# A change to a kernel

A Trainium2 kernel in raw Bass. Each change is traced through the code before it is run; then its result is given, and at the end why.

## The inputs

From the reference program:

~~~python
kernel_name = 'mk_adj_preln_d2_adj_r2_2010b6'
_drawn_inputs = setup_inputs
def setup_inputs(seed: int=0):
    np.random.seed(seed)
    _w = jnp.asarray
    def _rec_inputs():
        import jax
        import jax.numpy as jnp
        _gk = jax.random.key(seed)
        x = -0.000929 + 1 * jax.random.normal(jax.random.fold_in(_gk, 1), (8192, 64), jnp.float32)
        _a = jax.random.bernoulli(jax.random.fold_in(_gk, 2), 0.000244141, (8192, 8192))
        _a = jnp.logical_or(_a, jnp.swapaxes(_a, -1, -2))
        _a = jnp.logical_or(_a, jnp.eye(8192, dtype=bool))
        _af = _a.astype(jnp.float32)
        _af = _af * jax.random.uniform(jax.random.fold_in(_gk, 3), (8192, 8192), jnp.float32, 0.05, 1)
        adj = _af
        return (x, adj)
    x, adj = _rec_inputs()
    def _L0_gnn_setup():
        import jax, jax.numpy as jnp
        import numpy as np
        P_DROP = 0.1
        key = jax.random.key(seed)
        k1, k2, k3 = jax.random.split(key, 3)
        N, D = (8192, 64)
        x = jax.random.normal(k1, (N, D), dtype=jnp.float32)
        adj = jax.random.uniform(k2, (N, N), dtype=jnp.float32)
        u = jax.random.uniform(k3, (N, D), dtype=jnp.float32)
        return {'x': x, 'adj': adj, 'u': u}
    _L0_gnn_all = _L0_gnn_setup()
    _L0_gnn_in = {k: v for k, v in _L0_gnn_all.items() if k in ('u',)}
    del _L0_gnn_all
    def _L1_gnn_setup():
        import jax, jax.numpy as jnp
        import numpy as np
        N = 8192
        F_IN = 64
        F_OUT = 64
        key = jax.random.key(seed)
        k1, k2, k3 = jax.random.split(key, 3)
        inp = jax.random.normal(k1, (N, F_IN), dtype=jnp.float32)
        adj = jax.random.uniform(k2, (N, N), dtype=jnp.float32)
        limit = np.sqrt(6.0 / (F_IN + F_OUT)).astype(np.float32)
        W = jax.random.uniform(k3, (F_IN, F_OUT), dtype=jnp.float32, minval=-limit, maxval=limit)
        b = jnp.zeros((F_OUT,), dtype=jnp.float32)
        return {'input': inp, 'adj': adj, 'W': W, 'b': b}
    _L1_gnn_all = _L1_gnn_setup()
    _L1_gnn_in = {k: v for k, v in _L1_gnn_all.items() if k in ('W', 'b')}
    del _L1_gnn_all
    return {'x': x, 'adj': adj, 'L0_gnn_u': _L0_gnn_in['u'], 'L1_gnn_W': _L1_gnn_in['W'], 'L1_gnn_b': _L1_gnn_in['b']}
def setup_inputs(seed=0):
    import zlib
    import numpy as np
    out = dict(_drawn_inputs(seed))
    spreads = {'L1_gnn_b': (0.0, 0.1)}
    factors = {}
    for name, (base, spread) in spreads.items():
        noise = np.random.default_rng([zlib.crc32(name.encode()), seed]).standard_normal(out[name].shape)
        drawn = base * np.exp(spread * noise) if base else spread * noise
        out[name] = jnp.asarray(drawn.astype(out[name].dtype))
    for name, factor in factors.items():
        out[name] = (out[name] * factor).astype(out[name].dtype)
    return out
~~~

## The kernel

This version passes the check below. Lines that stand in the diff are not repeated here, as marked.

~~~python
import concourse.bass as bass
from concourse import mybir
from contextlib import ExitStack
P = 128
N = 8192
D = 64
BLK = 512
BLOCKS = N // BLK
# ... lines 9 to 31 stand in the diff
EPS = 1e-05
# ... lines 33 to 39 stand in the diff
        self.kind, self.i = kind, i
def stays(i, k):
# ... lines 42 to 57 stand in the diff
        def unevenness(n):
            after = [(a + b) / max(1, w) for a, b, w in zip(done, work(left[n][0]), whole)]
            behind = max((1 - len(q) / s for q, s in zip(left, sizes) if q), default=0) - (1 - len(left[n]) / sizes[n])
            return 20 * (max(after) - min(after)) - behind
        choice = min((n for n, q in enumerate(left) if q and (n < 2 or len(merged) >= lead or not any(left[:2]))),
                     key=unevenness)
        batch = left[choice].pop(0)
        done = [a + b for a, b in zip(done, work(batch))]
        merged.append(batch)
    return [t for batch in merged for t in batch]
def order_of_units():
    units, row_end = [], {}
    seen = set()
    behind = []
    for s in range(BLOCKS + 1):
        split, whole, last = [], [], []
        if s < BLOCKS:
# ... lines 75 to 82 stand in the diff
            if s == BLOCKS or i % EVERY == s % EVERY:
                ks = [k for k in range(i + BAND + 1, s) if (i, k) not in seen]
                seen.update((i, k) for k in ks)
                again.append([Unit("two", i, k) for k in ks])
                for t in again[-1]:
                    t.batch = s
        kept = [[Unit("two", i, s - 1)] for i in range(max(0, s - 1 - BAND), s)] if s else []
        half = len(again) // 2
        second = kept[:1] + again[:half] + kept[1:2] + again[half:] + kept[2:]
        second = [q for q in second if q]
        if s == BLOCKS:
            second.sort(key=lambda batch: -len(batch))
            early = second[:EARLY_SUMS]
            units += [t for batch in behind for t in batch]
            units += [t for batch in early for t in batch[:-1]] + [batch[-1] for batch in early]
            units += [t for batch in second[EARLY_SUMS:] for t in batch]
            break
        now = second[:-1] if len(second) > 3 else second
        units += first
        for batch in behind:
            units += batch
        units += evenly([[[t] for t in split], [[t] for t in whole], now], max(0, LEAD - len(first)))
        units += last
        behind = second[len(now):]
        row_end[s] = max(n for n, t in enumerate(units) if t.i == s and t.kind != "two")
    return units, row_end
def plan():
    units, row_end = order_of_units()
    where = {}
    loads, sums = [], []
    last_use = {}
    for n, u in enumerate(units):
        u.n = n
        last_use[(u.i, u.k), u.kind == "two" and not stays(u.i, u.k)] = n
    for n, u in enumerate(units):
        again = u.kind == "two" and not stays(u.i, u.k)
        kept = u.kind == "two" and not again
# ... lines 120 to 126 stand in the diff
    free = [-1] * (SLOTS - SCRATCH_SLOTS) + [BLOCKS] * SCRATCH_SLOTS
    holder = [None] * SLOTS
    uses = [0] * SLOTS
    for load in loads:
        slot = min(range(SLOTS), key=lambda q: free[q])
        load["slot"], load["before"] = slot, holder[slot]
# ... lines 133 to 152 stand in the diff
            open_sums[key] = Sum(*key[:2])
            open_sums[key].first = u.n
            sums.append(open_sums[key])
        u.sum = open_sums[key]
# ... lines 157 to 169 stand in the diff
        taken = r["taken"] = max(taken, r["at"] + (2 if r["row"] in (None, BLOCKS - 1) else CHAIN))
    copies = 0
    for n, r in enumerate(results):
        r["index"] = n
        for q in sorted(r["sums"], key=lambda q: q.last):
            q.copy = copies
            q.result = n
            copies += 1
    bank_free = [(-1, None)] * SUM_BANKS
    for q in sorted(sums, key=lambda q: q.first):
        bank = min(range(SUM_BANKS), key=lambda b: bank_free[b][0])
        q.bank, q.before = bank, bank_free[bank][1]
        assert bank_free[bank][0] < q.first, "more open sums than banks"
# ... lines 183 to 207 stand in the diff
        fold_w = sb("fold_w", [P, D])
        pair_w = sb("pair_w", [P, 2 * D])
        bias = sb("bias", [P, D])
        eps = sb("eps", [P, 1])
        total = sb("total", [P, N // P])
        square = sb("square", [P, N // P])
        dev = sb("dev", [P, N // P])
        total2 = sb("total2", [P, TILES])
        square2 = sb("square2", [P, TILES])
        dev2 = sb("dev2", [P, TILES])
        centred2 = sb("centred2", [P, TILES, D])
        squares2 = sb("squares2", [P, TILES, D])
        scratch = blocks[:, SLOTS - SCRATCH_SLOTS:SLOTS, :].rearrange("p s n -> p (s n)")
        u_sb = scratch[:, 0:N // P * D].rearrange("p (t d) -> p t d", d=D)
        centred = scratch[:, N // P * D:2 * N // P * D].rearrange("p (t d) -> p t d", d=D)
        x_squares = sums_sb[:, :, :].rearrange("p b (t d) -> p b t d", d=D)
        banks = ctx.enter_context(nc.psum_tensor("banks", [P, SUM_BANKS, BLK], f32))
        row_banks = ctx.enter_context(nc.psum_tensor("row_banks", [P, ROW_BANKS, BLK], f32))
        block_arrived = [sem(f"block_arrived{n}") for n in range(SLOTS)]
        x_arrived = [sem(f"x_arrived{n}") for n in range(len(GROUPS))]
        u_arrived = [sem(f"u_arrived{n}") for n in range(len(GROUPS))]
        weights_arrived = sem("weights_arrived")
        cleared = sem("cleared")
        constants = sem("constants")
        x_step = sem("x_step")
        warm = sem("warm")
        x_centred = sem("x_centred")
        x_squared = sem("x_squared")
        x_summed = sem("x_summed")
        x_dev = sem("x_dev")
        x_scale = sem("x_scale")
# ... lines 239 to 250 stand in the diff
        h2_step = sem("h2_step")
# ... lines 252 to 273 stand in the diff
        def _(sp):
            t = slice(0, GROUPS[0][1] * TILES)
            sp.dma_start(rows[:, t, :], x[:, t, :]).then_inc(x_arrived[0], 16)
            sp.dma_start(u_sb[:, t, :], u[:, t, :]).then_inc(u_arrived[0], 16)
# ... lines 278 to 291 stand in the diff
            order = sorted(range(BLOCKS), key=lambda i: last_result_of[i])
            for i in order:
                sp.wait_ge(result_used, last_result_of[i] + 1)
                sp.dma_start(out[:, tiles_of(i), :], rows[:, tiles_of(i), :]).then_inc(stored, 16)
            sp.wait_ge(stored, 16 * BLOCKS)
        @block.gpsimd
        def _(pool):
            nc.gpsimd.memset(eps[:, :], EPS).then_inc(cleared, 1)
            nc.gpsimd.memset(fold[:, :], 0.0).then_inc(cleared, 1)
            nc.gpsimd.memset(pair_w[:, :], 0.0).then_inc(cleared, 1)
            pool.wait_ge(cleared, 3)
            nc.gpsimd.affine_select(out=fold[:, :], in_=fold[:, :], compare_op=ALU.not_equal, fill=1.0,
                                    base=0, pattern=[[-1, D]], channel_multiplier=1).then_inc(cleared, 1)
            nc.gpsimd.affine_select(out=pair_w[:, 0:D], in_=pair_w[:, 0:D], compare_op=ALU.not_equal, fill=1.0,
                                    base=0, pattern=[[-1, D]], channel_multiplier=1).then_inc(cleared, 1)
            pool.wait_ge(cleared, 5)
            nc.gpsimd.affine_select(out=fold[:, :], in_=fold[:, :], compare_op=ALU.not_equal, fill=1.0,
                                    base=-D, pattern=[[-1, D]], channel_multiplier=1).then_inc(constants, 1)
            pool.dma_start(pair_w[D:P, D:2 * D], w).then_inc(weights_arrived, 16)
            pool.dma_start(fold_w[0:D, :], w).then_inc(weights_arrived, 16)
            pool.dma_start(fold_w[D:P, :], w).then_inc(weights_arrived, 16)
            pool.dma_start(bias[:, :], b.rearrange("(a n) -> a n", a=1).to_broadcast([P, D]))\
                .then_inc(weights_arrived, 16)
            for g, (k0, k1) in enumerate(GROUPS):
                t = slice(k0 * TILES, k1 * TILES)
                pool.wait_ge(u_arrived[g], 16)
                nc.gpsimd.tensor_scalar(u_sb[:, t, :], u_sb[:, t, :], DROP, 1.0 / (1.0 - DROP),
                                        ALU.is_ge, ALU.mult).then_inc(keep_ready, 1)
                pool.wait_ge(keep_ready, g + 1)
                pool.wait_ge(x_scale, g + 1)
                shape = [P, (k1 - k0) * TILES, D]
                nc.gpsimd.tensor_tensor(u_sb[:, t, :], u_sb[:, t, :], square[:, t].unsqueeze(2).to_broadcast(shape),
                                        ALU.mult).then_inc(keep_scaled, 1)
        @block.scalar
        def _(act):
            for g, (k0, k1) in list(enumerate(GROUPS))[1:]:
                t = slice(k0 * TILES, k1 * TILES)
                act.dma_start(rows[:, t, :], x[:, t, :]).then_inc(x_arrived[g], 16)
                act.dma_start(u_sb[:, t, :], u[:, t, :]).then_inc(u_arrived[g], 16)
            act.wait_ge(cleared, 1)
            def square_x(g):
                t = slice(GROUPS[g][0] * TILES, GROUPS[g][1] * TILES)
                act.wait_ge(x_centred, g + 1)
                n = t.stop - t.start
                nc.scalar.activation(x_squares[:, g % COPY_BUFS, 0:n, :], centred[:, t, :], ACT.Square)\
                    .then_inc(x_squared, 1)
            def deviation_x(g):
                t = slice(GROUPS[g][0] * TILES, GROUPS[g][1] * TILES)
# ... lines 340 to 400 stand in the diff
            def link(semaphore, instruction):
                steps[0] += 1
                instruction.then_inc(semaphore, 1)
                dve.wait_ge(semaphore, steps[0])
            def tiles_of_group(g):
                k0, k1 = GROUPS[g]
                return slice(k0 * TILES, k1 * TILES), [P, (k1 - k0) * TILES, D]
            def centre_x(g):
                t, shape = tiles_of_group(g)
                dve.wait_ge(x_arrived[g], 16)
                link(x_step, nc.vector.tensor_reduce(total[:, t], rows[:, t, :], AX.X, ALU.add))
                link(x_step, nc.vector.tensor_scalar(total[:, t], total[:, t], -1.0 / D, None, ALU.mult))
                nc.vector.tensor_tensor(centred[:, t, :], rows[:, t, :], total[:, t].unsqueeze(2).to_broadcast(shape),
                                        ALU.add).then_inc(x_centred, 1)
            def sum_squares_x(g):
                t, _ = tiles_of_group(g)
                dve.wait_ge(x_squared, g + 1)
                n = t.stop - t.start
                nc.vector.tensor_reduce(square[:, t], x_squares[:, g % COPY_BUFS, 0:n, :], AX.X, ALU.add)\
                    .then_inc(x_summed, 1)
            def scale_x(g):
                t, _ = tiles_of_group(g)
                dve.wait_ge(x_dev, g + 1)
                nc.vector.reciprocal(square[:, t], dev[:, t]).then_inc(x_scale, 1)
# ... lines 425 to 445 stand in the diff
                instruction.then_inc(h2_step, 1)
                dve.wait_ge(h2_step, h2_steps[0])
            def row_of_layer_1(r):
                s = r["row"]
                shape = [P, TILES, D]
                mine = rows[:, tiles_of(s), :]
                bank = row_banks[:, r["index"] % ROW_BANKS, :].rearrange("p (t e) -> p t e", e=2 * D)
                dve.wait_ge(result_ready, r["index"] + 1)
                link2(nc.vector.tensor_tensor(mine, mine, bank[:, :, 0:D], ALU.add))
                link2(nc.vector.tensor_reduce(total2[:, :], mine, AX.X, ALU.add))
                link2(nc.vector.tensor_scalar(total2[:, :], total2[:, :], -1.0 / D, None, ALU.mult))
                link2(nc.vector.tensor_tensor(centred2[:, :, :], mine, total2[:, :].unsqueeze(2).to_broadcast(shape),
                                              ALU.add))
                link2(nc.vector.tensor_tensor(squares2[:, :, :], centred2[:, :, :], centred2[:, :, :], ALU.mult))
                nc.vector.tensor_reduce(square2[:, :], squares2[:, :, :], AX.X, ALU.add).then_inc(h2_summed, 1)
                if s > 0:
                    link2(nc.vector.tensor_tensor(mine, mine, bank[:, :, D:2 * D], ALU.add))
                dve.wait_ge(weights_arrived, 64)
                nc.vector.tensor_tensor(mine, mine, bias[:, :].unsqueeze(1).to_broadcast(shape), ALU.add)\
# ... lines 465 to 486 stand in the diff
                dve.wait_ge(result_ready, r["index"] + 1)
                if r["index"] >= 1:
# ... lines 489 to 513 stand in the diff
                            row_of_layer_1(r)
                        else:
                            part_of_layer_2(r)
        @block.tensor
        def _(pe):
            def multiply(t):
                q = t.sum
                bank = banks[:, q.bank, :]
                first, last = t.n == q.first, t.n == q.last
# ... lines 523 to 564 stand in the diff
                    pe.wait_ge(cleared, 5)
                    pe.wait_ge(weights_arrived, 64)
                if r["index"] >= ROW_BANKS:
                    pe.wait_ge(result_used, r["index"] - ROW_BANKS + 1)
                for q in r["sums"]:
                    pe.wait_ge(sum_copied, q.copy + 1)
                bank = row_banks[:, r["index"] % ROW_BANKS, :]
                of = {q.kind: sums_sb[:, q.copy % COPY_BUFS, :] for q in r["sums"]}
                for j in range(TILES):
                    cols = slice(j * P, (j + 1) * P)
                    if r["row"] is None:
                        [only] = of.values()
                        done = nc.tensor.matmul(bank[:, j * D:(j + 1) * D], only[:, cols], fold_w[:, :],
                                                start=True, stop=True)
                    else:
# ... lines 580 to 588 stand in the diff
                done.then_inc(result_ready, 1)
            for t in units + [None] * 4:
                at = t.n if t else at + 1
                if t:
                    multiply(t)
                for r in results:
                    if r["at"] + 1 == at:
                        transpose_out(r)
GROUP_OF = {k: g for g, (k0, k1) in enumerate(GROUPS) for k in range(k0, k1)}
def kernel(x, adj, L0_gnn_u, L1_gnn_W, L1_gnn_b):
    import numpy as np
    import concourse.bacc as bacc
    from concourse.bass_utils import run_bass_kernel_spmd
    def by_partition(a):
        return np.ascontiguousarray(np.asarray(a).reshape(N // P, P, D).transpose(1, 0, 2))
    blocks = np.ascontiguousarray(
        np.asarray(adj).reshape(BLOCKS, BLK, BLOCKS, PARTS, PART_TILES, P).transpose(0, 2, 3, 5, 4, 1)
    ).reshape(BLOCKS * BLOCKS * PARTS, P, PART_TILES * BLK)
    arrays = {"x": by_partition(x), "adj": blocks, "u": by_partition(L0_gnn_u),
              "w": np.ascontiguousarray(L1_gnn_W), "b": np.ascontiguousarray(L1_gnn_b)}
    nc = bacc.Bacc("TRN2", target_bir_lowering=False, num_devices=1)
    args = [nc.dram_tensor(f"in_{name}", a.shape, mybir.dt.from_np(a.dtype), kind="ExternalInput").ap()
            for name, a in arrays.items()]
    out = nc.dram_tensor("out", (P, N // P, D), mybir.dt.float32, kind="ExternalOutput").ap()
    bass_gnn(nc, *args, out)
    r = run_bass_kernel_spmd(nc, [{f"in_{name}": a for name, a in arrays.items()}], core_ids=[0])
    return np.ascontiguousarray(r.results[0]["out"].transpose(1, 0, 2)).reshape(N, D)
~~~

## The check

Each version is built for the chip and then run in the instruction-level simulator with its race detector on. The run must end, and the outputs must be finite and agree with the reference within bounds. A version can fail by a data race, a semaphore race, a deadlock, NaN or inf, wrong values, a read of memory that it has not written, or a refusal by the build. The simulator fills memory that was never written with NaN and refuses most reads of bytes that still belong to an earlier tile.

## Change 1, to the kernel above

~~~diff
--- before.py
+++ after.py
@@ -9,23 +9,17 @@
 TILES = BLK // P
 PARTS = 2
 PART_TILES = TILES // PARTS
-BAND = 2
-WIDER_ROWS = 1
+BAND = 3
+WIDER_ROWS = 0
 EVERY = 3
 EARLY_SUMS = 4
-SLOTS = 24
-CHUNK_TILES = 1
-CHUNKS = TILES // CHUNK_TILES
-SPLIT_BUFS = 8
+SLOTS = 36
 COPY_BUFS = 3
-H2_BUFS = EVERY + 1
-PAIR_BUFS = 2
 SUM_BANKS = 6
 ROW_BANKS = 2
 CHAIN = 4
 LEAD = 4
 FIRST_WHOLE = 2
-SPLIT_AHEAD = 2
 GROUPS = [(0, 1), (1, 2)] + [(k, k + 2) for k in range(2, BLOCKS, 2)]
 SCRATCH_SLOTS = 8
 DROP = 0.1
@@ -33,7 +27,6 @@
 class Unit:
     def __init__(self, kind, i, k):
         self.kind = kind
-        self.unsplit = kind in ("plain", "both")
         self.i, self.k = i, k
 class Sum:
     def __init__(self, kind, i):
@@ -42,16 +35,15 @@
     return k <= i + BAND + (i < WIDER_ROWS)
 def evenly(queues, lead):
     def work(batch):
-        total = [0, 0, 0]
+        total = [0, 0]
         for t in batch:
-            total[0] += 16 if t.unsplit else 8
-            total[1] += 0 if t.unsplit else 11
-            total[2] += 0 if t.kind == "two" and stays(t.i, t.k) else 14
+            total[0] += 16 if t.kind == "both" else 8
+            total[1] += 0 if t.kind == "two" and stays(t.i, t.k) else 12
         if batch[0].kind == "two":
             total[0] += 3
         return total
     whole = [sum(w) for w in zip(*(work(b) for q in queues for b in q))]
-    done, merged = [0, 0, 0], []
+    done, merged = [0, 0], []
     left = [list(q) for q in queues]
     sizes = [len(q) for q in queues]
     while any(left):
@@ -75,8 +67,6 @@
             split = sorted((Unit("one", s, k) for k in range(s, BLOCKS)), key=lambda t: stays(s, t.k))
             whole = [Unit("both", s, k) for k in range(s)]
             whole, last = whole[:-1], whole[-1:]
-            if s == 0:
-                split = [Unit("plain" if k % 2 else "one", 0, k) for k in range(BLOCKS)]
         first, whole = whole[:FIRST_WHOLE], whole[FIRST_WHOLE:]
         again = []
         for i in range(s - BAND - 1):
@@ -120,7 +110,7 @@
         if kept:
             u.loads = where[u.i, u.k]
         else:
-            keep = u.kind in ("one", "plain") and stays(u.i, u.k)
+            keep = u.kind == "one" and stays(u.i, u.k)
             last = last_use[(u.i, u.k), False] if keep else n
             u.loads = where[u.i, u.k] = [{"i": u.i, "k": u.k, "part": part, "last": last} for part in range(PARTS)]
             loads += u.loads
@@ -133,20 +123,11 @@
         uses[slot] += 1
         load["arrived"] = 16 * uses[slot]
         load["scratch"] = slot >= SLOTS - SCRATCH_SLOTS and holder[slot] is None
-        last = load["last"] - (0 if units[load["last"]].unsplit else SPLIT_AHEAD)
-        holder[slot], free[slot] = load, last + load["part"] / PARTS
-    chunks = unsplits = 0
-    for u in units:
-        u.first_chunk = chunks
-        if u.unsplit:
-            unsplits += 1
-        else:
-            chunks += CHUNKS
-        u.chunks, u.unsplits = chunks, unsplits
+        holder[slot], free[slot] = load, load["last"] + load["part"] / PARTS
     open_sums = {}
     for u in units:
         if u.kind == "two":
-            key = ("band", u.i, 0) if u.k <= u.i + BAND else ("batch", u.i, u.batch)
+            key = ("band", u.i, (u.k - u.i) // 2) if u.k <= u.i + BAND else ("batch", u.i, u.batch)
         else:
             key = (u.kind, u.i, 0)
         if key not in open_sums:
@@ -157,13 +138,13 @@
         u.sum.last = u.n
     results = []
     for s in sums:
-        if s.kind in ("one", "plain", "both"):
+        if s.kind in ("one", "both"):
             s.at = row_end[s.i]
         else:
             s.at = s.last
     for s, at in row_end.items():
-        results.append({"at": at, "row": s, "sums": [q for q in sums if q.kind in ("one", "plain", "both") and q.i == s]})
-    results += [{"at": q.at, "row": None, "i": q.i, "sums": [q]} for q in sums if q.kind not in ("one", "plain", "both")]
+        results.append({"at": at, "row": s, "sums": [q for q in sums if q.kind in ("one", "both") and q.i == s]})
+    results += [{"at": q.at, "row": None, "i": q.i, "sums": [q]} for q in sums if q.kind not in ("one", "both")]
     results.sort(key=lambda r: r["at"])
     taken = 0
     for r in results:
@@ -183,25 +164,20 @@
         bank_free[bank] = (q.at, q)
     return units, loads, results
 def bass_gnn(nc, x, adj, u, w, b, out):
-    f32, f32r = mybir.dt.float32, mybir.dt.float32r
+    f32 = mybir.dt.float32
     ALU, ACT, AX = mybir.AluOpType, mybir.ActivationFunctionType, mybir.AxisListType
     units, loads, results = plan()
     last_result_of = {}
     for r in results:
         last_result_of[r["row"] if r["row"] is not None else r["i"]] = r["index"]
     copied = {q.copy: q for r in results for q in r["sums"]}
-    last_h2_use = {t.k: t for t in units if t.kind == "two"}
     with ExitStack() as ctx:
         def sb(name, shape, dt=f32):
             return ctx.enter_context(nc.sbuf_tensor(name, shape, dt))
         def sem(name):
             return ctx.enter_context(nc.semaphore(name))
         blocks = sb("blocks", [P, SLOTS, PART_TILES * BLK])
-        adj_hi = sb("adj_hi", [P, SPLIT_BUFS, CHUNK_TILES * BLK], f32r)
-        adj_lo = sb("adj_lo", [P, SPLIT_BUFS, CHUNK_TILES * BLK], f32r)
-        features = sb("features", [P, N // P, 2 * D], f32r)
-        pair = sb("pair", [P, PAIR_BUFS, TILES, 2 * D])
-        h2_split = sb("h2_split", [P, H2_BUFS, TILES, 2 * D], f32r)
+        features = sb("features", [P, N // P, 2 * D])
         rows = sb("rows", [P, N // P, D])
         sums_sb = sb("sums_sb", [P, COPY_BUFS, BLK])
         fold = sb("fold", [P, D])
@@ -239,12 +215,7 @@
         keep_ready = sem("keep_ready")
         keep_scaled = sem("keep_scaled")
         xd_ready = sem("xd_ready")
-        xd_hi_ready = sem("xd_hi_ready")
-        xd_split_ready = sem("xd_split_ready")
-        adj_hi_ready = sem("adj_hi_ready")
-        adj_lo_ready = sem("adj_lo_ready")
-        chunk_used = sem("chunk_used")
-        unsplit_used = sem("unsplit_used")
+        part_used = sem("part_used")
         sum_copied = sem("sum_copied")
         result_ready = sem("result_ready")
         result_used = sem("result_used")
@@ -252,22 +223,12 @@
         h2_summed = sem("h2_summed")
         h2_dev = sem("h2_dev")
         h2_ready = sem("h2_ready")
-        pair_ready = sem("pair_ready")
-        pair_arrived = sem("pair_arrived")
         stored = sem("stored")
         block = ctx.enter_context(nc.Block())
         def wait_sum_complete(eng, q):
-            t = units[q.last]
-            if t.unsplit:
-                eng.wait_ge(unsplit_used, PARTS * t.unsplits)
-            else:
-                eng.wait_ge(chunk_used, t.chunks)
+            eng.wait_ge(part_used, PARTS * (q.last + 1))
         def arrived(eng, load):
             eng.wait_ge(block_arrived[load["slot"]], load["arrived"])
-        def chunk_of(t, c):
-            load = t.loads[c * PARTS // CHUNKS]
-            at = c * CHUNK_TILES % PART_TILES * BLK
-            return load, blocks[:, load["slot"], at:at + CHUNK_TILES * BLK]
         def tiles_of(k):
             return slice(k * TILES, (k + 1) * TILES)
         @block.sync
@@ -278,14 +239,9 @@
             for load in loads:
                 before = load["before"]
                 if before is not None:
-                    t = units[before["last"]]
-                    if t.unsplit:
-                        sp.wait_ge(unsplit_used, PARTS * (t.unsplits - 1) + before["part"] + 1)
-                    else:
-                        sp.wait_ge(adj_lo_ready, t.first_chunk + (before["part"] + 1) * CHUNKS // PARTS)
+                    sp.wait_ge(part_used, PARTS * before["last"] + before["part"] + 1)
                 elif load["scratch"]:
-                    sp.wait_ge(xd_split_ready, len(GROUPS))
-                    sp.wait_ge(unsplit_used, PARTS * units[BLOCKS - 1].unsplits)
+                    sp.wait_ge(xd_ready, len(GROUPS))
                 sp.dma_start(blocks[:, load["slot"], :],
                              adj[(load["i"] * BLOCKS + load["k"]) * PARTS + load["part"], :, :])\
                     .then_inc(block_arrived[load["slot"]], 16)
@@ -340,61 +296,30 @@
                 act.wait_ge(x_summed, g + 1)
                 nc.scalar.activation(dev[:, t], square[:, t], ACT.Sqrt, bias=eps[:, 0:1], scale=1.0 / D)\
                     .then_inc(x_dev, 1)
-            def xd_hi(g):
-                t = slice(GROUPS[g][0] * TILES, GROUPS[g][1] * TILES)
-                act.wait_ge(xd_ready, g + 1)
-                nc.scalar.activation(features[:, t, 0:D], centred[:, t, :], ACT.Copy).then_inc(xd_hi_ready, 1)
-            def split(t, chunks=range(CHUNKS)):
-                for c in chunks:
-                    n = t.first_chunk + c
-                    load, chunk = chunk_of(t, c)
-                    arrived(act, load)
-                    if n >= SPLIT_BUFS:
-                        act.wait_ge(chunk_used, n - SPLIT_BUFS + 1)
-                    nc.scalar.activation(adj_hi[:, n % SPLIT_BUFS, :], chunk, ACT.Copy).then_inc(adj_hi_ready, 1)
             def copy_out(r):
                 for q in sorted(r["sums"], key=lambda q: q.copy):
                     wait_sum_complete(act, q)
                     if q.copy >= COPY_BUFS:
                         act.wait_ge(result_ready, copied[q.copy - COPY_BUFS].result + 1)
-                    height = D if q.kind == "plain" else P
-                    nc.scalar.activation(sums_sb[0:height, q.copy % COPY_BUFS, :], banks[0:height, q.bank, :], ACT.Copy)\
+                    nc.scalar.activation(sums_sb[:, q.copy % COPY_BUFS, :], banks[:, q.bank, :], ACT.Copy)\
                         .then_inc(sum_copied, 1)
-            def place_pair(s):
-                act.wait_ge(h2_ready, s + 1)
-                act.wait_ge(pair_ready, s + 1)
-                act.dma_start(features[:, tiles_of(s), :].bitcast(f32), pair[:, s % PAIR_BUFS, :, :])\
-                    .then_inc(pair_arrived, 16)
             def deviation(s):
                 act.wait_ge(h2_summed, s + 1)
                 nc.scalar.activation(dev2[:, :], square2[:, :], ACT.Sqrt, bias=eps[:, 0:1], scale=1.0 / D)\
                     .then_inc(h2_dev, 1)
             nc.scalar.activation(dev[:, 0:1], eps[:, 0:1], ACT.Sqrt).then_inc(warm, 1)
             act.wait_ge(warm, 1)
-            for g in range(len(GROUPS) + 1):
-                ahead = [t for t in units[:BLOCKS] if g and GROUP_OF[t.k] == g - 1 and not t.unsplit]
-                for t in ahead:
-                    split(t, range(CHUNKS // 2))
-                if g < len(GROUPS):
-                    square_x(g)
-                for t in ahead:
-                    split(t, range(CHUNKS // 2, CHUNKS))
-                if g < len(GROUPS):
-                    deviation_x(g)
-                if g:
-                    xd_hi(g - 1)
+            for g in range(len(GROUPS)):
+                square_x(g)
+                deviation_x(g)
             for t in units[BLOCKS:] + [None] * 4:
                 at = t.n if t else at + 1
-                if t and not t.unsplit:
-                    split(t)
                 for r in results:
                     if r["at"] + 1 == at:
                         copy_out(r)
                 for r in results:
                     if r["taken"] == at and r["row"] is not None:
                         deviation(r["row"])
-                    if r["taken"] + 2 == at and r["row"] is not None and r["row"] < BLOCKS - 1:
-                        place_pair(r["row"])
         @block.vector
         def _(dve):
             steps = [0]
@@ -425,21 +350,8 @@
             def drop_x(g):
                 t, _ = tiles_of_group(g)
                 dve.wait_ge(keep_scaled, g + 1)
-                nc.vector.scalar_tensor_tensor(out=centred[:, t, :], in0=centred[:, t, :], scalar=0.0,
+                nc.vector.scalar_tensor_tensor(out=features[:, t, 0:D], in0=centred[:, t, :], scalar=0.0,
                                                in1=u_sb[:, t, :], op0=ALU.max, op1=ALU.mult).then_inc(xd_ready, 1)
-            def xd_lo(g):
-                t, _ = tiles_of_group(g)
-                dve.wait_ge(xd_hi_ready, g + 1)
-                nc.vector.tensor_tensor(features[:, t, D:2 * D], centred[:, t, :], features[:, t, 0:D].bitcast(f32),
-                                        ALU.subtract).then_inc(xd_split_ready, 1)
-            def split(t, chunks=range(CHUNKS)):
-                for c in chunks:
-                    n = t.first_chunk + c
-                    dve.wait_ge(adj_hi_ready, n + 1)
-                    _, chunk = chunk_of(t, c)
-                    nc.vector.tensor_tensor(adj_lo[:, n % SPLIT_BUFS, :], chunk,
-                                            adj_hi[:, n % SPLIT_BUFS, :].bitcast(f32), ALU.subtract)\
-                        .then_inc(adj_lo_ready, 1)
             h2_steps = [0]
             def link2(instruction):
                 h2_steps[0] += 1
@@ -465,22 +377,10 @@
                     .then_inc(result_used, 1)
                 dve.wait_ge(h2_dev, s + 1)
                 link2(nc.vector.reciprocal(square2[:, :], dev2[:, :]))
-                h2 = pair[:, s % PAIR_BUFS, :, D:2 * D]
-                split_h2 = h2_split[:, s % H2_BUFS, :, :]
-                if s >= PAIR_BUFS:
-                    dve.wait_ge(pair_arrived, 16 * (s - PAIR_BUFS + 1))
-                link2(nc.vector.scalar_tensor_tensor(
-                    out=h2, in0=centred2[:, :, :], scalar=0.0,
-                    in1=square2[:, :].unsqueeze(2).to_broadcast(shape), op0=ALU.max, op1=ALU.mult))
-                if s >= H2_BUFS:
-                    dve.wait_ge(chunk_used, last_h2_use[s - H2_BUFS].chunks)
-                link2(nc.vector.tensor_copy(split_h2[:, :, 0:D], h2))
-                nc.vector.tensor_tensor(split_h2[:, :, D:2 * D], h2, split_h2[:, :, 0:D].bitcast(f32),
-                                        ALU.subtract).then_inc(h2_ready, 1)
-                if s < BLOCKS - 1:
-                    mine = features[:, tiles_of(s), :].bitcast(f32)
-                    nc.vector.tensor_tensor(pair[:, s % PAIR_BUFS, :, 0:D], mine[:, :, 0:D], mine[:, :, D:2 * D],
-                                            ALU.add).then_inc(pair_ready, 1)
+                nc.vector.scalar_tensor_tensor(
+                    out=features[:, tiles_of(s), D:2 * D], in0=centred2[:, :, :], scalar=0.0,
+                    in1=square2[:, :].unsqueeze(2).to_broadcast(shape), op0=ALU.max, op1=ALU.mult)\
+                    .then_inc(h2_ready, 1)
             def part_of_layer_2(r):
                 mine = rows[:, tiles_of(r["i"]), :]
                 bank = row_banks[:, r["index"] % ROW_BANKS, 0:TILES * D].rearrange("p (t d) -> p t d", d=D)
@@ -489,25 +389,16 @@
                     dve.wait_ge(result_used, r["index"])
                 nc.vector.tensor_tensor(mine, mine, bank, ALU.add).then_inc(result_used, 1)
             for g in range(len(GROUPS) + 1):
-                ahead = [t for t in units[:BLOCKS] if g and GROUP_OF[t.k] == g - 1 and not t.unsplit]
                 if g < len(GROUPS):
                     centre_x(g)
                 if g:
                     scale_x(g - 1)
-                for t in ahead:
-                    split(t, range(CHUNKS // 2))
                 if g < len(GROUPS):
                     sum_squares_x(g)
                 if g:
                     drop_x(g - 1)
-                for t in ahead:
-                    split(t, range(CHUNKS // 2, CHUNKS))
-                if g:
-                    xd_lo(g - 1)
             for t in units[BLOCKS:] + [None] * 4:
                 at = t.n if t else at + 1
-                if t and not t.unsplit:
-                    split(t)
                 for r in results:
                     if r["taken"] == at:
                         if r["row"] is not None:
@@ -523,42 +414,25 @@
                 if first and q.before is not None:
                     pe.wait_ge(sum_copied, q.before.copy + 1)
                 if t.kind == "one" and t.i == 0:
-                    pe.wait_ge(xd_split_ready, GROUP_OF[t.k] + 1)
-                if t.kind == "plain":
                     pe.wait_ge(xd_ready, GROUP_OF[t.k] + 1)
-                if t.kind == "two":
+                if t.kind in ("two", "both"):
                     pe.wait_ge(h2_ready, t.k + 1)
-                if t.unsplit:
+                for j in range(TILES):
+                    load, at = t.loads[j // PART_TILES], j % PART_TILES * BLK
+                    if j % PART_TILES == 0:
+                        arrived(pe, load)
+                    moving = blocks[:, load["slot"], at:at + BLK]
+                    k = t.k * TILES + j
                     if t.kind == "both":
-                        pe.wait_ge(pair_arrived, 16 * (t.k + 1))
-                    width = D if t.kind == "plain" else 2 * D
-                    for j in range(TILES):
-                        load, at = t.loads[j // PART_TILES], j % PART_TILES * BLK
-                        if j % PART_TILES == 0:
-                            arrived(pe, load)
-                        k = t.k * TILES + j
-                        weights = centred[:, k, :] if t.kind == "plain" else features[:, k, :].bitcast(f32)
-                        done = nc.tensor.matmul(bank[0:width, :], weights,
-                                                blocks[:, load["slot"], at:at + BLK],
+                        done = nc.tensor.matmul(bank, features[:, k, :], moving,
                                                 start=first and j == 0, stop=last and j == TILES - 1)
-                        if j % PART_TILES == PART_TILES - 1:
-                            done.then_inc(unsplit_used, 1)
-                    return
-                for c in range(CHUNKS):
-                    n = t.first_chunk + c
-                    pe.wait_ge(adj_lo_ready, n + 1)
-                    for jj in range(CHUNK_TILES):
-                        j = c * CHUNK_TILES + jj
-                        if t.kind == "one":
-                            weights = features[:, t.k * TILES + j, :]
-                        else:
-                            weights = h2_split[:, t.k % H2_BUFS, j, :]
-                        cols = slice(jj * BLK, (jj + 1) * BLK)
-                        nc.tensor.matmul(bank, weights, adj_hi[:, n % SPLIT_BUFS, cols],
-                                         start=first and j == 0, stop=False)
-                        done = nc.tensor.matmul(bank, weights, adj_lo[:, n % SPLIT_BUFS, cols],
-                                                start=False, stop=last and j == TILES - 1)
-                    done.then_inc(chunk_used, 1)
+                    else:
+                        half = j % 2 * D
+                        of = D if t.kind == "two" else 0
+                        done = nc.tensor.matmul(bank[half:half + D, :], features[:, k, of:of + D], moving,
+                                                start=first and j < 2, stop=last and j >= TILES - 2)
+                    if j % PART_TILES == PART_TILES - 1:
+                        done.then_inc(part_used, 1)
             def transpose_out(r):
                 if r["index"] == 0:
                     pe.wait_ge(constants, 1)
@@ -580,9 +454,6 @@
                         at = j * 2 * D
                         if "both" in of:
                             nc.tensor.matmul(bank[:, at:at + 2 * D], of["both"][:, cols], pair_w[:, :],
-                                             start=True, stop=False)
-                        if "plain" in of:
-                            nc.tensor.matmul(bank[:, at:at + D], of["plain"][0:D, cols], fold[0:D, :],
                                              start=True, stop=False)
                         done = nc.tensor.matmul(bank[:, at:at + D], of["one"][:, cols], fold[:, :],
                                                 start=len(of) == 1, stop=True)
~~~

### Trace

1. Hunks in order.
 - Constants: BAND 2→3, WIDER_ROWS 1→0, SLOTS 24→36; the chunk, pair and split counts go.
 - `Unit` and `evenly`: `unsplit` goes, and two work totals replace three.
 - Row 0 order: the "plain" override goes.
 - `plan`: `keep`, slot release at `last + part / PARTS`, band key `(u.k - u.i) // 2`, results without "plain".
 - Buffers: adj_hi, adj_lo, pair and h2_split go; features becomes f32.
 - Semaphores: `part_used` replaces chunk_used and unsplit_used; the split and pair ones go.
 - SP: slot waits. ACT: splitting and place_pair go, full-height copies. DVE: drop_x and h2 write features directly. PE: fp32 matmuls, halves of a bank for "one" and "two". transpose_out: "plain" goes.

2. Space, since 12 slots come in. blocks 36×4096 = 147456; features 64×128×4 = 32768; rows 16384; sums_sb 6144; together 202752. Small ones: fold 256, fold_w 256, pair_w 512, bias 256, eps 4, total/square/dev 768, the three [P,4] tiles 48, centred2 and squares2 2048: 4148. Total 206900 B against about 208 KiB. It leaves about 5,900 B, so padding of a few small tensors fits. PSUM stays at 6 + 2 = 8 banks.

3. Row 0 order. `sorted(..., key=stays)` gives k = 4..15, then 0..3. Unit 0 waits `xd_ready` ≥ GROUP_OF[4]+1 = 4; the last group gives 9. Does the preamble get there without PE? ACT runs square_x(g), deviation_x(g). DVE runs centre_x(g), scale_x(g-1), sum_squares_x(g), drop_x(g-1). deviation_x(0) needs x_summed 1, from DVE's g=0 trip; scale_x(0) comes in trip 1. No trip waits forwards, and no wait there names PE.

4. Preamble data. drop_x reads `centred` and `u_sb` and writes `features[:, t, 0:D]`. centred's write reaches the DVE again by x_centred → x_squared, waited on in sum_squares_x before drop_x. u_sb is ordered by keep_scaled. The scratch slots are overwritten only after `sp.wait_ge(xd_ready, len(GROUPS))`. All nine drops then are complete, and each followed ACT's read of centred by x_dev → x_scale → keep_scaled. The old second wait covered PE's "plain" reads of centred, which are gone.

5. Slots. Unit n increments part_used after j=1 and j=3, to 2n+1 and 2n+2. A load replacing (last n, part p) waits `PARTS * n + p + 1`: exact for both parts. The first 28 loads (units 0..13) take the ordinary slots; unit 14 takes slot 0, waiting for 1. Scratch starts at free=16, so row 1 reaches it after units 2..11 have been recycled. Can the kept blocks fill all slots? At step s the remaining k ≥ s entries are 4+3+2+1 = 10 units, plus four with k = s-1 and at most a deferred one: 15 units, 30 slots. Six remain, so a slot whose last user precedes the load's unit always exists. PE consumed the old contents after their arrival wait, so two DMAs never share a slot semaphore in flight.

6. Coverage of "two". At s, kept takes i = s-4..s-1 with k = s-1, distances 0..3, all `stays`. `again` takes k ≥ i+4. At s=16 the rest, i ≤ 11, follows. Each pair appears once, and `where` holds every kept block.

7. Open sums against six banks. In step s: "one", "both", one batch, one band1 (i=s-4 closes before i=s-3 opens, by queue order) and one band0: five. At s=16: behind opens band0 of 14, band1 of 12 is open, and four early sums (i=1,4,7 of three units, another of two) stay open: six. Row 15 has been released by `row_end`. The printed assertion is met, with nothing spare.

8. Can PE wait on h2 that needs PE's later units? Row s-1 ends at n, taken n+4; ACT must first copy results ending up to n+3. For s=1: first is empty, lead 4, so two(0,0) is at n+5 at the earliest. s=2: one first plus three; again n+5. s≥3: two first plus two of lead, n+5 or later; `behind` needs only the older h2. At s=16 row 15 is taken at n+2, while seven early units without k=15 follow two(14,14), so h2[15] is first needed at n+9. No cycle there. "both"(s,s-1) is held as `last`.

9. Copy ring. ACT's copy c waits for the result of c-3. Suppose a row ends at n with copies c, c+1, followed by results at n+1..n+3: copy c+4 needs c+1, transposed after unit n+1. PE's third result waits result_used of the row, which DVE increments before its `h2_dev` wait. So ACT reaches `deviation` without needing what it provides. The chain moves forward.

10. PE halves. j even writes `bank[0:64]`, j odd `bank[64:128]`, start for j<2 only. The Trainium skill's PSUM page says that a starting matmul clears the bank on the quadrants it writes, so j=1's start clears quadrants 2 and 3 and leaves j=0's sum. Output partitions start at 64, a legal column tile for M=64; both operands are fp32, output 512 columns. `done` at j=1 stands for j=0 too, since the TensorE page states matmuls complete in program order.

11. Arithmetic. The lower and upper halves are partial sums over even and odd tiles; fold (two stacked identities) and fold_w (w twice) add them. "both" has xd in 0:64 and h2 in 64:128, matching pair_w's identity and w corners. Row 0 has only "one", so `len(of) == 1` starts its group; columns D:2D are not read for s=0. Every copied bank has all 128 partitions written.

12. features. h2 of s goes to D:2D after row s's result, which follows all "one" reads of block s (rows i ≤ s). "two" and "both" wait `h2_ready ≥ t.k + 1`; xd for every k was waited on by PE in row 0. Thus no NaN half is read. Reciprocal to h2 is still linked; centred2 is next overwritten after later linked DVE steps.

13. Remaining places: removed semaphores have no printed user left; `evenly` zips pairs with pairs; last_result_of takes the larger index of the two band results. The line choosing which result waits for weights is left out and unchanged.

14. Forecast: no fault found. The riskiest new access is PE's read of the h2 half of features, closed by `pe.wait_ge(h2_ready, t.k + 1)`; next is the six-bank count at the end, which fits exactly. A pass is expected.

Verdict before the run: it passes the check (chance of passing: 90 in 100).

### Result

The version passed the check. It also gave the right result on a Trainium2 chip.

## Why change 1 passed

A near version deadlocked:

~~~text
DeadlockException: Deadlock detected!
simulate(): machine quiescent with 21 timeline(s) still parked — deadlock:
  Core 0: PE waits for SP, SP waits for PE.
  Core 0: PE is stuck at I-3968 (Matmult, kernel.py:432): block_arrived35 (Sem135) is 32 and must be >= 48. SP I-671 (DMACopy, kernel.py:245) would add 16, but SP is stuck at it; 4 more instructions would add to it.
  Core 0: SP is stuck at I-671 (DMACopy, kernel.py:245): part_used (Sem167) is 384 and must be >= 393. PE I-3969 (Matmult, kernel.py:432) would add 1, but comes 1 instruction after I-3968, where PE is stuck; 399 more instructions would add to it.
[cut]
~~~

From that version to this one:

~~~diff
--- before.py
+++ after.py
@@ -10,5 +10,5 @@
 PARTS = 2
 PART_TILES = TILES // PARTS
-BAND = 4
+BAND = 3
 WIDER_ROWS = 0
 EVERY = 3
~~~

The easiest place to break is slot choice. `slot = min(range(SLOTS), key=lambda q: free[q])` never tests that the old block's last use precedes the new block's unit; `sp.wait_ge(part_used, PARTS * before["last"] + before["part"] + 1)` then enforces whatever was chosen. `BAND = 3` against `SLOTS = 36` keeps it right. At step s at most 4+3+2+1 kept blocks with k ≥ s, four with k = s-1 and one deferred are held: 15 units, 30 slots, so six remain for passing loads.

With `BAND = 4` the same bound is 15+5+1 = 21 units, 42 slots, above 36. The message shows the result. PE has finished 192 units (part_used 384) and waits in unit 192 for `block_arrived35` to reach 48. SP, stuck before the DMA that would add those 16, needs part_used 393 = 2·196+0+1, the first part of unit 196. That lies four units after the stuck one, so neither moves. The deciding rule comes from the code: a slot's last user must precede the unit being loaded.

The trace in hindsight. The forecast was right. Step 5 decided it: its 15 units, 30 slots and six left recount correctly, and the near version fails exactly there. Step 13 is false in "last_result_of takes the larger index of the two band results": the loop overwrites for every result with that row or `r["i"]`, batches included, so it is the largest of all the row's results; row 1's batch (k = 13, 14, 15) ends at the last step, after both its bands. The ordering it supported still holds. Step 14 put the h2 wait and the six banks first, though slot capacity was what a one-number change broke. The result settles the six-bank count of step 7, the space sum of step 2 and the copy ring of step 9 for this build. Step 13 is also false in saying that the line choosing which result waits for weights is left out: the diff prints it, unchanged, as `if r["index"] == 0:`, and `pe.wait_ge(weights_arrived, 64)` stands under it, so the first result that PE transposes waits.

To carry over. When a change widens how long blocks stay resident in a fixed slot pool, count the most slots held at once and check that every recycled slot's last user comes before the unit that its new load feeds.
